# A change to a kernel

A Trainium2 kernel in raw Bass. Each change is traced through the code before it is run; then its result is given, and at the end why.

## The inputs

The reference program's inputs, by name, type and shape:

~~~text
x: float32 [128, 128, 384]
adj: float32 [128, 128, 128]
L0_gnn_Wl: float32 [2, 384, 384]
L0_gnn_bl: float32 [2, 384]
L0_gnn_Ws: float32 [2, 384, 384]
L0_gnn_bs: float32 [2, 384]
L0_gnn_Wr: float32 [2, 384, 384]
L0_gnn_br: float32 [2, 384]
L0_gnn_ln_w: float32 [2, 384]
L0_gnn_ln_b: float32 [2, 384]
L0_ffn_enc_w: float32 [384, 64]
L0_ffn_enc_b: float32 [64]
L0_ffn_sw_w: float32 [64, 8]
L0_ffn_sw_b: float32 [8]
L0_ffn_w1: float32 [8, 384, 64]
L0_ffn_b1: float32 [8, 64]
L0_ffn_w2: float32 [8, 64, 384]
L0_ffn_b2: float32 [8, 384]
~~~

## The kernel

This version passes the check below. Parts that the changes do not touch are left out, as marked.

~~~python
from contextlib import ExitStack
import numpy as np
import concourse.bass as bass
from concourse import mybir
F32 = mybir.dt.float32
F32R = mybir.dt.float32r
I32 = mybir.dt.int32
U32 = mybir.dt.uint32
ALU = mybir.AluOpType
ACT = mybir.ActivationFunctionType
AX_X = mybir.AxisListType.X
P = 128
# ... lines 13 to 18 left out
def build(nc, x, adj, Wl, bl, Ws, bs, Wr, br, ln_w, ln_b,
          enc_w, enc_b, sw_w, sw_b, w1, b1, w2, b2, out):
    B, S, D = x.shape
    L = Wl.shape[0]
    C = D // P
    E, _, R = w1.shape
    TOKENS = B * S
    T = 2
    TILE = T * P
    TILES = TOKENS // TILE + E
    CAP = TOKENS + TILE
    TAIL = E * CAP
    WORDS = D + 4
    SCALE, SHIFT, PROB, ID = D, D + 1, D + 2, D + 3
    BATCH = 4
    RING = 8
# ... lines 35 to 39 left out
    with ctx:
        def sb(name, shape, dt=F32, where=ctx):
            return where.enter_context(nc.sbuf_tensor(name, shape, dt))
        def sem(name):
            return ctx.enter_context(nc.semaphore(name))
# ... lines 45 to 47 left out
        bank = [ctx.enter_context(nc.psum_tensor(f"bank{k}", [P, 512], F32)) for k in range(8)]
        ident = sb("ident", [P, P])
        ident_r = sb("ident_r", [P, P], F32R)
        w1_all = sb("w1_all", [P, E, C, R])
        w2_top = sb("w2_top", [P, E, D], F32R)
        w2_bottom = sb("w2_bottom", [P, E, D], F32R)
        b1_col = sb("b1_col", [P, E])
        tile_row = sb("tile_row", [1, TILES], I32)
        expert_words = sb("expert_words", [1, TILES // RING], I32)
        again = sb("again", [P, TILES, T], I32)
# ... lines 58 to 72 left out
        with gnn_ctx:
# ... lines 74 to 81 left out
            def ring_sb(n, name, shape, dt=F32):
                return [sb(f"{name}{k}", shape, dt, gnn_ctx) for k in range(n)]
# ... lines 84 to 108 left out
            rows = sb("rows", [P, RING, WORDS], F32, gnn_ctx)
# ... lines 110 to 126 left out
            earlier = sb("earlier", [P, P], F32, gnn_ctx)
# ... lines 128 to 199 left out
            PART = P // BATCH
# ... lines 201 to 278 left out
            with nc.Block() as block:
                @block.sync
                def _(sp):
# ... lines 282 to 293 left out
                    def step(i, key):
                        if known(i + 3, 0, key + 3):
                            load_x(i + 3, (key + 3) % 2)
                        if known(i + 1, 0, key + 1):
                            load_adj(i + 1, (key + 1) % ADJS)
                        if known(i - LAG, 1, key):
                            load_residual(i - LAG)
# ... lines 301 to 339 left out
                def _(pe):
                    def turn_h(v, n):
# ... lines 342 to 348 left out
                        rows = h0 if l == 0 else h1[key % 2]
                        for c in range(C):
                            last = pe.transpose(hT_bank[:, c * P:(c + 1) * P], rows[:, c * P:(c + 1) * P], ident[:])
                        last.then_inc(hT_done, 1)
                    def project(o, l, m, k):
                        for c in range(C):
# ... lines 355 to 357 left out
                            last = pe.matmul(o, lo, w_hi(l, m, c), start=False, stop=(c == C - 1), skip_group_check=True)
                        return last
                    def own_products(u, n, k):
# ... lines 361 to 364 left out
                        for c in range(C):
# ... lines 366 to 369 left out
                            last = pe.matmul(own_bank[:], lo, own_w_hi, start=False, stop=(c == C - 1), skip_group_check=True)
# ... lines 371 to 419 left out
                    def logits(s, k, n):
                        pe.wait_ge(route_made, 1)
                        pe.wait_ge(hThi_ready, n)
                        for c in range(C):
                            for t in range(BATCH):
                                last = pe.matmul(logit_rows_of[t * PART:(t + 1) * PART, :], route_w[:, c, :],
# ... lines 426 to 446 left out
                    def make_router():
                        pe.wait_ge(const_in, 16 * CONST_LOADS)
                        for c in range(C):
                            last = pe.transpose(setup_bank[0:R, c * P:(c + 1) * P], enc_in[:, c, :], ident[:])
# ... lines 451 to 457 left out
                    def turn_weights(l):
                        pe.wait_ge(wt_in[l], 16 * 3)
                        for m in range(3):
                            for dc in range(C):
# ... lines 462 to 464 left out
                                for oc in range(C):
                                    last = pe.transpose(weight_banks[n % 3][:, oc * P:(oc + 1) * P],
# ... lines 467 to 476 left out
                    def step(i, key):
                        for half, u, _, v, t in slots(i, key):
                            n = passed(i)
                            if u:
                                n, odd = number(u, half)
                                project_left(u, n, odd)
                                project_right(u, n, odd)
                            turning = half == 1 and sample(i, key, TURN_LAG)
                            routed = half == 0 and sample(i, key, LOGIT_LAG)
                            counted = half == 1 and batch_end(i, key, PLACE_LAG)
                            scored = half == 1 and batch_end(i, key, LOGIT_LAG)
                            if routed:
                                pe.wait_ge(x1T_copied, routed[0] + 1)
                                if routed[1] % BATCH == BATCH - 1:
                                    logits(*routed, n + 2 if t else UNITS)
                            if counted:
                                places(*counted, n, u)
                            if turning:
                                turn_x1_first(*turning, n)
                            if scored:
                                turn_logits(*scored, n)
                            if u:
                                turn_delta(n)
                            if turning:
                                turn_x1_last(*turning, n + 2 if t else UNITS)
                            if t:
                                turn_h(t, n + 2)
                            if v:
                                own_products(v, n + 1, 1 - odd)
                            if u:
                                aggregate(n, odd)
                            if u and isinstance(i, int) and i == 0:
                                make_router()
# ... lines 510 to 530 left out
                def _(act):
# ... lines 532 to 572 left out
                    def high_right(n):
                        act.wait_ge(right_done, n + 1)
                        act.copy(right_hi[:], right_bank[:, 0:D]).then_inc(righthi_ready, 1)
                    def high_deltaT(n):
# ... lines 577 to 579 left out
                        act.copy(turned_hi[:], turned_bank[:, TURNED]).then_inc(deltaThi_ready, 1)
                    def take_logits(s, k):
# ... lines 582 to 584 left out
                        act.copy(logit_rows[:], logit_rows_of).then_inc(rows_taken, BATCH)
# ... lines 586 to 600 left out
                    def copy_x1T(s, k, n):
# ... lines 602 to 606 left out
                        act.copy(x1T[:, k % BATCH, 0:2 * P], turned_bank[:, TURNED_X1]).then_inc(x1T_copied, 1)
# ... lines 608 to 613 left out
                    def split_w2(e, copy):
                        if copy == 0:
# ... lines 616 to 618 left out
                            act.copy(w2_spare_top[e % 2][R:P, :], w2_top[R:P, e, :].bitcast(F32)).then_inc(w2_spare_made, 1)
# ... lines 620 to 624 left out
                        else:
                            act.wait_ge(w2_spare_made, 2 * (e + 1))
                            act.copy(w2_bottom[0:LOW, e, :], w2_bottom[0:LOW, e, :].bitcast(F32)).then_inc(w2_high_made, 1)
                    def high_weights(l):
                        for m in range(3):
                            for dc in range(C):
                                n = (l * 3 + m) * C + dc
                                act.wait_ge(wT_done, n + 1)
                                act.copy(w_hi(l, m, dc), weight_banks[n % 3][:, 0:D]).then_inc(wT_hi_made, 1)
                    def step(i, key):
                        for half, u, _, v, t in slots(i, key):
                            n = passed(i)
                            finished = half == 1 and sample(i, key, LAG + 1)
                            turned_over = half == 0 and sample(i, key, LOGIT_LAG)
                            routed = half == 0 and batch_end(i, key, LOGIT_LAG)
                            compared = half == 0 and batch_end(i, key, CHOICE_LAG)
                            if u:
                                n, odd = number(u, half)
                                seed_left(u, n)
                                seed_right(u, n)
                            if turned_over:
                                copy_x1T(*turned_over, n)
                            if u:
                                exponentials(n, odd)
                                if half == (0 if isinstance(i, int) and i < LAG else 1) and known(i + 2, 0, key + 2):
                                    normalise_x(i + 2, key % 2)
                                self_term(n, odd)
                            if v:
                                seed_own(v, n + 1, 1 - odd)
                            if w2_turn(i, half):
                                split_w2(*w2_turn(i, half))
                            if u:
                                high_left(n)
                            if finished:
                                relu(finished[0])
                            if u:
                                high_right(n)
                                high_deltaT(n)
                            if t:
                                copy_hT(n + 2, odd, t[1], routed)
                            elif routed:
                                take_logits(*routed)
                            if compared:
                                route_odds(compared[0])
# ... lines 669 to 683 left out
                def _(dve):
# ... lines 685 to 701 left out
                    def masked_sums(u, n, odd):
# ... lines 703 to 710 left out
                        dve.tensor_tensor_reduce(delta[:], score_bank[:, EXPO], adj_in[key % ADJS][:], 1.0, 0.0,
                                                 ALU.mult, ALU.add, sum_all[odd][:]).then_inc(delta_ready, 1)
                        dve.wait_ge(delta_ready, n + 1)
                        dve.tensor_tensor_reduce(diagonal[:], delta[:], ident[:], 1.0, 0.0,
                                                 ALU.mult, ALU.add, sum_own[odd][:]).then_inc(own_ready, 1)
                    def denominator(n, odd):
# ... lines 717 to 719 left out
                        dve.tensor_scalar(denom[odd][:], exp_sum[odd][:], DENOM_EPS, sum_all[odd][:, 0:1],
                                          ALU.mult, ALU.add).then_inc(denom_done, 1)
# ... lines 722 to 729 left out
                    def centre(w, n, odd):
                        dve.wait_ge(stats_done, n + 1)
                        o = ctx_banks[odd][:, 0:D]
                        dve.scalar_tensor_tensor(o, o, mv[odd][:, 0:1], gamma[:, w[1], :],
                                                 ALU.subtract, ALU.mult).then_inc(centred, 1)
                    def scale_shift(w, n, odd):
# ... lines 736 to 746 left out
                        dve.scalar_tensor_tensor(o, ctx_banks[odd][:, 0:D], out_scale[odd][:, 0:1], beta[:, l, :],
                                                 ALU.mult, ALU.add).then_inc(tail_done, 1)
# ... lines 749 to 756 left out
                    def low_deltaT(n):
# ... lines 758 to 760 left out
                        dve.tensor_tensor(turned_lo[:], turned_bank[:, TURNED], turned_hi[:].bitcast(F32),
                                          ALU.subtract).then_inc(deltaTlo_ready, 1)
                    def residual(s, k):
                        dve.wait_ge(relu_done, s + 1)
                        dve.wait_ge(xres_loaded, 16 * (s + 1))
                        if not isinstance(s, int) or s >= RING:
                            dve.wait_ge(scattered[k], 16 // RING * (s - k))
                        dve.tensor_tensor(rows[:, k, 0:D], tail_out[:], x_res[:], ALU.add).then_inc(x1_ready, 1)
                    def low_weights(l):
                        for m in range(3):
                            for dc in range(C):
                                n = (l * 3 + m) * C + dc
                                dve.wait_ge(wT_hi_made, n + 1)
                                dve.tensor_tensor(w_lo(l, m, dc), weight_banks[n % 3][:, 0:D],
                                                  w_hi(l, m, dc).bitcast(F32), ALU.subtract).then_inc(wT_lo_made, 1)
                    def x1_stats(s, k):
# ... lines 777 to 779 left out
                        dve.bn_stats(x1_bn[:], rows[:, k, 0:D]).then_inc(x1_bn_done, 1)
# ... lines 781 to 785 left out
                    def read_logits(s, k):
                        first = k - (BATCH - 1)
# ... lines 788 to 798 left out
                    def compare_logits(s):
# ... lines 800 to 805 left out
                        dve.tensor_tensor(below[:], neg_logits[:], lowest[:].unsqueeze(2).broadcast_to([P, BATCH, E]),
                                          ALU.subtract).then_inc(below_ready, BATCH)
                    def weigh(s, k):
                        first = k - (BATCH - 1)
                        dve.wait_ge(odds_ready, s + 1)
                        dve.tensor_reduce(odds_sum[:], odds[:], AX_X, ALU.add).then_inc(odds_sum_done, BATCH)
# ... lines 812 to 818 left out
                        dve.reciprocal(rows[:, first:first + BATCH, PROB], odds_sum[:]).then_inc(prob_ready, BATCH)
# ... lines 820 to 834 left out
                    def number_rows(s, k):
                        first = k - (BATCH - 1)
# ... lines 837 to 839 left out
                        dve.tensor_copy(row_words[:, first:first + BATCH, ID], ids[:]).then_inc(ids_done, BATCH)
                        dve.wait_ge(ids_done, s + 1)
                        dve.tensor_scalar(ids[:], ids[:], float(BATCH * P), None, ALU.add).then_inc(ids_moved, BATCH)
                    def destinations(s, k):
                        first = k - (BATCH - 1)
# ... lines 845 to 848 left out
                        dve.tensor_reduce(dest[:], placed[:], AX_X, ALU.add).then_inc(dest_done, BATCH)
                        dve.wait_ge(dest_done, s + 1)
                        dve.tensor_copy(dest_words[:, first:first + BATCH], dest[:]).then_inc(dest_ready, BATCH)
# ... lines 852 to 861 left out
                    def tile_table():
# ... lines 863 to 865 left out
                        dve.tensor_tensor(o["held"], ends_of[0:TILES, :], o["bases"], ALU.subtract).then_inc(table, 1)
                        dve.tensor_copy(o["ends"][:, 0:E], ends_of[0:TILES, :]).then_inc(table, 1)
# ... lines 868 to 871 left out
                        dve.tensor_scalar(o["rounded"], o["rough"], ROUNDER, None, ALU.add).then_inc(table, 1)
                        dve.wait_ge(table, 4)
                        dve.tensor_scalar(o["tiles_of"], o["rounded"], ROUNDER, None, ALU.subtract).then_inc(table, 1)
# ... lines 875 to 879 left out
                        dve.tensor_reduce(o["tiles_upto"], o["lower_tiles"], AX_X, ALU.add).then_inc(table, 1)
# ... lines 881 to 884 left out
                        dve.tensor_reduce(o["expert"], o["behind"], AX_X, ALU.add).then_inc(table, 1)
# ... lines 886 to 893 left out
                        dve.scalar_tensor_tensor(o["in_expert"], o["skip"], -float(TILE), o["straight"],
                                                 ALU.mult, ALU.add).then_inc(table, 1)
                        dve.wait_ge(table, 11)
                        dve.tensor_reduce(o["end"], o["own_end"], AX_X, ALU.add).then_inc(table, 1)
                        dve.wait_ge(table, 12)
                        dve.scalar_tensor_tensor(o["in_buckets"], o["expert"], float(CAP), o["in_expert"],
                                                 ALU.mult, ALU.add).then_inc(table, 1)
# ... lines 901 to 904 left out
                        dve.tensor_tensor(o["twice"], o["in_buckets"], o["row"], ALU.subtract).then_inc(table, 1)
# ... lines 906 to 909 left out
                        dve.tensor_reduce(experts_by_word[:], placed_experts[:].rearrange("a (b k) -> a b k", k=RING),
                                          AX_X, ALU.add).then_inc(table, 1)
# ... lines 912 to 919 left out
                    def constants():
                        for k in range(2):
                            dve.memset(own_seed[:, :, SLOT[k]], 0.0).then_inc(seed_cleared, 1)
                        dve.memset(w2_bottom[R:P, :, :].bitcast(F32), 0.0).then_inc(w2_cleared, 1)
# ... lines 924 to 932 left out
                        dve.tensor_copy(ident_r[:], ident[:]).then_inc(ident_r_made, 1)
                    def centre_encoder():
                        turned_enc = setup_bank[0:R, 0:C * P]
                        dve.wait_ge(encT_done, 1)
                        dve.tensor_reduce(enc_sum[:], turned_enc, AX_X, ALU.add).then_inc(enc_summed, 1)
# ... lines 938 to 940 left out
                        dve.tensor_scalar(encT[:], turned_enc.rearrange("r (c p) -> r c p", c=C), enc_mean[:, 0:1], None,
                                          ALU.subtract).then_inc(encT_made, 1)
# ... lines 943 to 951 left out
                    def step(i, key):
                        for half, u, w, v, _ in slots(i, key):
# ... lines 954 to 960 left out
                            if half == 0 and isinstance(i, int) and i < LAG:
# ... lines 962 to 983 left out
                            if half == 0 and known(i + 2, 0, key + 2) and not (isinstance(i, int) and i < LAG):
# ... lines 985 to 1006 left out
                    assert C == 3
# ... lines 1008 to 1014 left out
                    def first_steps(i, key):
                        step(i, key)
                        if isinstance(i, int) and i == 0:
                            dve.wait_ge(filled, 1)
                            dve.wait_ge(const_in, 16 * CONST_LOADS)
                            dve.tensor_scalar(encb_wide[:], ones[0:R, :], encb_col[:, 0:1], None, ALU.mult
# ... lines 1021 to 1026 left out
                def _(pool):
                    def split_hT(n, odd, l):
                        pool.wait_ge(hThi_ready, n + 1)
                        if not isinstance(n, int) or n > 1:
                            pool.wait_ge(right_done, n - 1)
                        pool.tensor_tensor(own_lo[:, l, :, SLOT[odd]], hT[:].rearrange("p (c t) -> p c t", c=C),
                                           own_hi[:, l, :, SLOT[odd]].bitcast(F32), ALU.subtract).then_inc(hTlo_ready, 1)
                    def x1_scale(s, k):
# ... lines 1035 to 1038 left out
                        pool.tensor_scalar(x1_t[:], x1_mv[:, 1:2], LN_INPUT_EPS, None, ALU.add).then_inc(x1_eps_added, 1)
                        pool.wait_ge(x1_eps_added, s + 1)
                        pool.tensor_tensor(rows[:, k, SCALE:SCALE + 1], x1_t[:], minus_half[:, 0:1], ALU.pow
# ... lines 1042 to 1044 left out
                        pool.tensor_scalar(rows[:, k, SHIFT:SHIFT + 1], x1_mv[:, 0:1], rows[:, k, SCALE:SCALE + 1], -1.0,
                                           ALU.mult, ALU.mult).then_inc(x1_scale_ready, 1)
                    def count(s, k):
# ... lines 1048 to 1057 left out
                        pool.tensor_tensor(now[:, 1:5, :], one_hot[:], carry.unsqueeze(1).broadcast_to([P, BATCH, E]),
                                           ALU.add).then_inc(first_added, BATCH)
                        pool.wait_ge(first_added, s + 1)
                        pool.tensor_tensor(now[:, 2:5, :], now[:, 2:5, :], one_hot[:, 0:3, :], ALU.add
                                           ).then_inc(second_added, BATCH)
                        pool.wait_ge(second_added, s + 1)
                        pool.tensor_tensor(now[:, 3:5, :], now[:, 3:5, :], one_hot[:, 0:2, :], ALU.add
                                           ).then_inc(third_added, BATCH)
                        pool.wait_ge(third_added, s + 1)
                        pool.tensor_tensor(now[:, 4:5, :], now[:, 4:5, :], one_hot[:, 0:1, :], ALU.add
                                           ).then_inc(counts_ready, BATCH)
                    def scatter(s, slot):
                        pool.wait_ge(dest_ready, s + 1)
                        pool.nop(nofuse=True)
                        pool.indirect_dma_start(
                            buckets, bass.IndirectOffsetOnAxis(ap=dest_words[:, slot:slot + 1].bitcast(U32), axis=0),
                            rows[:, slot, :], None
# ... lines 1075 to 1091 left out
                    def square_denominator(n, odd):
                        pool.wait_ge(denom_done, n + 1)
                        if not isinstance(n, int) or n > 1:
# ... lines 1095 to 1098 left out
                    def layer_scale(n, odd):
                        pool.wait_ge(stats_done, n + 1)
                        pool.wait_ge(denomsq_done, n + 1)
                        pool.tensor_tensor(var_e[odd][:], mv[odd][:, 1:2], denom_sq[odd][:], ALU.add
                                           ).then_inc(eps_added, 1)
                        pool.wait_ge(eps_added, n + 1)
                        if not isinstance(n, int) or n > 1:
# ... lines 1106 to 1108 left out
                    def x_scale(s):
# ... lines 1110 to 1113 left out
                        pool.tensor_scalar(ln1_t[:], ln1_mv[:, 1:2], LN_INPUT_EPS, None, ALU.add
# ... lines 1115 to 1122 left out
                    def step(i, key):
                        for half, u, w, _, t in slots(i, key):
                            if half == 0 and isinstance(i, int) and i < LAG:
                                x_scale(i + 2)
                            if w:
                                layer_scale(*number(w, 1 - half))
                            if u:
                                n, odd = number(u, half)
                                square_denominator(n, odd)
                            measured = half == 1 and sample(i, key, TURN_LAG)
                            chosen = half == 0 and batch_end(i, key, PLACE_LAG)
                            if chosen:
                                count(*chosen)
                            for s, k, slot in leaving(i, key, half):
                                scatter(s, slot)
                            if u:
                                cut_high(n)
                                cut_low(n)
                            if half == 0 and known(i + 2, 0, key + 2) and not (isinstance(i, int) and i < LAG):
                                x_scale(i + 2)
                            if measured:
                                x1_scale(*measured)
                            if t:
                                split_hT(n + 2, odd, t[1])
                    pool.memset(minus_half[:], -0.5)
                    pool.memset(ident[:], 0.0).then_inc(zeroed, 1)
                    pool.wait_ge(zeroed, 1)
                    pool.nop(nofuse=True)
                    pool.affine_select(out=ident[:], in_=ident[:], compare_op=ALU.not_equal, fill=1.0,
# ... lines 1152 to 1167 left out
                    pool.iota(ids[:], pattern=[[P, BATCH]], base=0, channel_multiplier=1,
                              allow_small_or_imprecise_dtypes=True).then_inc(ids_made, 1)
                    pool.wait_ge(pads_cleared, 1)
                    pool.iota(pads[:].bitcast(I32)[:, :, ID], pattern=[[1, T]], base=TOKENS, channel_multiplier=T
                              ).then_inc(pads_made, 1)
                    for name, pattern, base, by_partition in (
                            ("bases", [[CAP, E]], FRONT, 0), ("experts", [[1, E + 1]], 0, 0), ("number", [[1, 1]], 0, 1),
                            ("straight", [[1, 1]], FRONT, TILE), ("lower", [[1, E], [-1, E]], 0, 0), ("position", [[1, T]], 0, T)):
                        pool.iota(per_tile[name][:], pattern=pattern, base=base, channel_multiplier=by_partition,
                                  allow_small_or_imprecise_dtypes=True).then_inc(row_consts, 1)
                    pool.wait_ge(row_consts, 6)
                    pool.nop(nofuse=True)
                    pool.tensor_scalar(per_tile["lower"][:], per_tile["lower"][:], 0.0, None, ALU.is_ge
                                       ).then_inc(route_consts_made, 1)
                    steps(pool, step)
        ffn_ctx = ExitStack()
# ... lines 1184 to 1234 stand in the diff
                        sp.wait_ge(scattered[k], 16 * (B // RING))
# ... lines 1236 to 1376 stand in the diff
                    for k in range(GELUS):
                        for row in (HIGH, LOW):
                            dve.memset(gelu_bottom[k][row:row + 1, :].bitcast(F32), 1.0).then_inc(ones_set, 1)
# ... lines 1380 to 1395 stand in the diff
                            pool.nop(nofuse=True)
# ... lines 1397 to 1409 stand in the diff
_INS = ["x", "adj", "L0_gnn_Wl", "L0_gnn_bl", "L0_gnn_Ws", "L0_gnn_bs", "L0_gnn_Wr", "L0_gnn_br",
        "L0_gnn_ln_w", "L0_gnn_ln_b", "L0_ffn_enc_w", "L0_ffn_enc_b", "L0_ffn_sw_w", "L0_ffn_sw_b",
        "L0_ffn_w1", "L0_ffn_b1", "L0_ffn_w2", "L0_ffn_b2"]
_OUTS = [((128, 128, 384), "float32")]
def kernel(**inputs):
    import numpy as _np
    import concourse.bacc as _bacc
    from concourse import mybir as _mybir
    from concourse.bass_utils import run_bass_kernel_spmd as _run
    nc = _bacc.Bacc("TRN2", target_bir_lowering=False, num_devices=1)
    arrays, args = {}, []
    for name in _INS:
        a = _np.ascontiguousarray(inputs[name])
        arrays[f"in_{name}_dram"] = a
        args.append(nc.dram_tensor(f"in_{name}_dram", a.shape, _mybir.dt.from_np(a.dtype), kind="ExternalInput").ap())
    for i, (shape, dtype) in enumerate(_OUTS):
# ... lines 1426 to 1431 left out
~~~

## The check

Each version is built for the chip and then run in the instruction-level simulator with its race detector on. The run must end, and the outputs must be finite and agree with the reference within bounds. A version can fail by a data race, a semaphore race, a deadlock, NaN or inf, wrong values, a read of memory that it has not written, or a refusal by the build. The simulator fills memory that was never written with NaN and refuses most reads of bytes that still belong to an earlier tile.

## Change 1, to the kernel above

~~~diff
--- before.py
+++ after.py
@@ -1184,51 +1184,52 @@
         with ffn_ctx:
             def ring_sb(n, name, shape, dt=F32):
                 return [sb(f"{name}{k}", shape, dt, ffn_ctx) for k in range(n)]
-            OUT_RING = 4
-            tok = ring_sb(RING, "tok", [P, T, WORDS])
-            n2_rows = ring_sb(2, "n2_rows", [P, T, D])
+            OUT_RING, HELD = 4, 12
+            assert TILES % HELD == 0
+            tok = ring_sb(HELD, "tok", [P, T, WORDS])
+            n2_rows = ring_sb(3, "n2_rows", [P, T, D])
             n2T = ring_sb(2, "n2T", [P, C, TILE])
-            w1_pick = ring_sb(2, "w1_pick", [P, C, 2, R])
-            b1_pick = ring_sb(2, "b1_pick", [P, 1])
+            w1_pick = ring_sb(3, "w1_pick", [P, C, 2, R])
+            b1_pick = ring_sb(3, "b1_pick", [P, 1])
             gelu_out = ring_sb(2, "gelu_out", [P, TILE])
             gelu_top = ring_sb(4, "gelu_top", [P, TILE], F32R)
             gelu_bottom = ring_sb(4, "gelu_bottom", [P, TILE], F32R)
             out_rows = ring_sb(OUT_RING, "out_rows", [P, T, D])
-            row_ids = ring_sb(RING, "row_ids", [P, T], I32)
-            tok_loaded = [sem(f"tok_loaded{k}") for k in range(RING)]
+            row_ids = ring_sb(HELD, "row_ids", [P, T], I32)
+            tok_loaded = [sem(f"tok_loaded{k}") for k in range(HELD)]
             stored = [sem(f"stored{k}") for k in range(OUT_RING)]
             ids_kept = sem("ids_kept")
             ones_set = sem("ones_set")
-            n2_act_ready, n2_dve_ready, turned, first_copied, last_copied = map(sem, (
-                "n2_act_ready", "n2_dve_ready", "turned", "first_copied", "last_copied"))
-            w1_picked, b1_picked, hidden_done, gelu_ready, gelu_top_ready, gelu_bottom_ready = map(sem, (
-                "w1_picked", "b1_picked", "hidden_done", "gelu_ready", "gelu_top_ready", "gelu_bottom_ready"))
-            y_done, y_ready = sem("y_done"), sem("y_ready")
-            turn_banks = ((bank[0], bank[1]), (bank[2], bank[3]))
-            hidden_banks = (bank[4], bank[5])
-            y_banks = (bank[6], bank[7])
-            OUTPUT, GELUS, DEPTH = 4, 4, 5
+            n2_act_ready, n2_dve_ready, first_copied, last_copied = map(sem, (
+                "n2_act_ready", "n2_dve_ready", "first_copied", "last_copied"))
+            w1_picked, b1_picked, gelu_ready, gelu_top_ready, gelu_bottom_ready = map(sem, (
+                "w1_picked", "b1_picked", "gelu_ready", "gelu_top_ready", "gelu_bottom_ready"))
+            products_done, y_ready = sem("products_done"), sem("y_ready")
+            turn_banks = ((bank[0][:, 0:2 * TILE], bank[1][:, 0:TILE]), (bank[2][:, 0:2 * TILE], bank[1][:, TILE:2 * TILE]))
+            hidden_banks = (bank[3][:, 0:TILE], bank[3][:, TILE:2 * TILE])
+            y_banks = ((bank[4], bank[5]), (bank[6], bank[7]))
+            TURN, COPY, HIDDEN, GELU, SPLIT, OUTPUT, DEPTH = 1, 2, 3, 4, 5, 6, 7
+            GELUS = 4
             def tiles(eng, step):
                 for i in range(TILES + DEPTH):
-                    step(i, i % RING)
+                    step(i)
             def read_words(eng):
                 return [eng.value_load(expert_words[0:1, b:b + 1], min_val=0, max_val=(1 << BITS * RING) - 1)
                         for b in range(TILES // RING)]
             def expert_in(words, j):
                 return (words[j // RING] >> (BITS * (j % RING))) & (E - 1)
             def there(j):
-                return not isinstance(j, int) or 0 <= j < TILES
-            def past(j, n):
-                return not isinstance(j, int) or j >= n
+                return 0 <= j < TILES
             with nc.Block() as block:
                 @block.sync
                 def _(sp):
-                    def load(j, k):
+                    def load(j):
+                        k = j % HELD
                         row = sp.value_load(tile_row[0:1, j:j + 1], min_val=0, max_val=TAIL)
-                        if past(j, RING):
-                            sp.wait_ge(y_ready, T * (j - RING) + T)
+                        if j >= HELD:
+                            sp.wait_ge(y_ready, T * (j - HELD) + T)
                             sp.nop(nofuse=True)
-                            sp.wait_ge(ids_kept, j - RING + 1)
+                            sp.wait_ge(ids_kept, j - HELD + 1)
                         sp.dma_start(tok[k][:], buckets[bass.ds(row, TILE), :].rearrange("(p t) w -> p t w", t=T)
                                      ).then_inc(tok_loaded[k], 16)
                     for k in range(RING):
@@ -1236,141 +1237,145 @@
                     sp.wait_ge(pads_stored, 16 * (E + 1))
                     sp.wait_ge(tiles_ready, 1)
                     for j in range(TILES):
-                        load(j, j % RING)
+                        load(j)
                     for k in range(OUT_RING):
                         sp.wait_ge(stored[k], 16 * T * (TILES // OUT_RING))
                 @block.tensor
                 def _(pe):
-                    def turn(j, k):
+                    def turn(j):
                         pe.wait_ge(n2_act_ready, j + 1)
                         pe.wait_ge(n2_dve_ready, j + 1)
-                        if past(j, 2):
+                        if j >= 2:
                             pe.wait_ge(first_copied, j - 1)
                             pe.wait_ge(last_copied, j - 1)
-                        first, last_bank = turn_banks[k % 2]
+                        first, last_bank = turn_banks[j % 2]
                         for c in range(C):
-                            o = first[:, c * TILE:(c + 1) * TILE] if c < 2 else last_bank[:, 0:TILE]
+                            o = first[:, c * TILE:(c + 1) * TILE] if c < 2 else last_bank
                             for t in range(T):
                                 last = pe.transpose(o[:, t * P:(t + 1) * P],
-                                                    n2_rows[k % 2][:, t, c * P:(c + 1) * P], ident[:])
-                        last.then_inc(turned, 1)
-                    def hidden(j, k):
+                                                    n2_rows[j % 3][:, t, c * P:(c + 1) * P], ident[:])
+                        return last
+                    def hidden(j):
                         pe.wait_ge(w1_picked, j + 1)
                         pe.wait_ge(first_copied, j + 1)
                         pe.wait_ge(last_copied, j + 1)
-                        if past(j, 2):
+                        if j >= 2:
                             pe.wait_ge(gelu_ready, j - 1)
-                        o = hidden_banks[k % 2][:, 0:TILE]
                         for c in range(C):
-                            last = pe.matmul(o, w1_pick[k % 2][:, c, :, :].rearrange("p h r -> p (h r)"),
-                                             n2T[k % 2][:, c, :], start=(c == 0), stop=(c == C - 1))
-                        last.then_inc(hidden_done, 1)
-                    def output(j, k):
+                            last = pe.matmul(hidden_banks[j % 2], w1_pick[j % 3][:, c, :, :].rearrange("p h r -> p (h r)"),
+                                             n2T[j % 2][:, c, :], start=(c == 0), stop=(c == C - 1))
+                        return last
+                    def output(j):
                         e = expert_in(words, j)
                         pe.wait_ge(gelu_top_ready, j + 1)
                         pe.wait_ge(gelu_bottom_ready, j + 1)
                         for t in range(T):
-                            if past(j, 1):
-                                pe.wait_ge(y_ready, T * (j - 1) + t + 1)
-                            o, rows = y_banks[t][:, 0:D], slice(t * P, (t + 1) * P)
-                            pe.matmul(o, gelu_top[k % GELUS][:, rows], w2_top[:, e, :], start=True, stop=False)
-                            pe.matmul(o, gelu_bottom[k % GELUS][:, rows], w2_bottom[:, e, :], start=False, stop=True
-                                      ).then_inc(y_done, 1)
-                    def step(i, k):
-                        if there(i - 1):
-                            turn(i - 1, k - 1)
-                        if there(i - 2):
-                            hidden(i - 2, k - 2)
+                            if j >= 2:
+                                pe.wait_ge(y_ready, T * (j - 2) + t + 1)
+                            o, rows = y_banks[j % 2][t][:, 0:D], slice(t * P, (t + 1) * P)
+                            pe.matmul(o, gelu_top[j % GELUS][:, rows], w2_top[:, e, :], start=True, stop=False)
+                            last = pe.matmul(o, gelu_bottom[j % GELUS][:, rows], w2_bottom[:, e, :], start=False, stop=True)
+                        return last
+                    def step(i):
+                        if there(i - TURN):
+                            last = turn(i - TURN)
+                        if there(i - HIDDEN):
+                            last = hidden(i - HIDDEN)
                         if there(i - OUTPUT):
-                            output(i - OUTPUT, (k - OUTPUT) % RING)
+                            last = output(i - OUTPUT)
+                        if TURN <= i < TILES + OUTPUT:
+                            last.then_inc(products_done, 1)
                     pe.wait_ge(tiles_ready, 2)
                     words = read_words(pe)
                     pe.wait_ge(ones_set, 3 * GELUS)
                     tiles(pe, step)
                 @block.scalar
                 def _(act):
-                    def normalise(j, k):
-                        act.wait_ge(tok_loaded[k], 16 // RING * (j - k) + 16)
-                        if past(j, 2):
-                            act.wait_ge(turned, j - 1)
-                        act.activation(n2_rows[k % 2][:, 0, :], tok[k][:, 0, 0:D], ACT.Identity,
+                    def normalise(j):
+                        k = j % HELD
+                        act.wait_ge(tok_loaded[k], 16 * (j // HELD) + 16)
+                        if j >= 3:
+                            act.wait_ge(products_done, j - 3 + TURN)
+                        act.activation(n2_rows[j % 3][:, 0, :], tok[k][:, 0, 0:D], ACT.Identity,
                                        bias=tok[k][:, 0, SHIFT:SHIFT + 1], scale=tok[k][:, 0, SCALE:SCALE + 1]
                                        ).then_inc(n2_act_ready, 1)
-                    def pick_w1(j, k):
+                    def pick_w1(j):
                         e = expert_in(words, j)
-                        if past(j, 2):
-                            act.wait_ge(hidden_done, j - 1)
-                        act.copy(w1_pick[k % 2][:], w1_all[:, e, :, :].unsqueeze(2).broadcast_to([P, C, 2, R])
+                        if j >= 3:
+                            act.wait_ge(products_done, j - 3 + HIDDEN)
+                        act.copy(w1_pick[j % 3][:], w1_all[:, e, :, :].unsqueeze(2).broadcast_to([P, C, 2, R])
                                  ).then_inc(w1_picked, 1)
-                        if past(j, 2):
-                            act.wait_ge(gelu_ready, j - 1)
-                        act.copy(b1_pick[k % 2][:], b1_col[:, bass.ds(e, 1)]).then_inc(b1_picked, 1)
-                    def copy_first(j, k):
-                        act.wait_ge(turned, j + 1)
-                        if past(j, 2):
-                            act.wait_ge(hidden_done, j - 1)
-                        act.copy(n2T[k % 2][:, 0:2, :].rearrange("p c t -> p (c t)"), turn_banks[k % 2][0][:, 0:2 * TILE]
+                        if j >= 3:
+                            act.wait_ge(gelu_ready, j - 2)
+                        act.copy(b1_pick[j % 3][:], b1_col[:, bass.ds(e, 1)]).then_inc(b1_picked, 1)
+                    def copy_first(j):
+                        act.wait_ge(products_done, j + TURN)
+                        if j >= 2:
+                            act.wait_ge(products_done, j - 2 + HIDDEN)
+                        act.copy(n2T[j % 2][:, 0:2, :].rearrange("p c t -> p (c t)"), turn_banks[j % 2][0]
                                  ).then_inc(first_copied, 1)
-                    def gelu(j, k):
-                        act.wait_ge(hidden_done, j + 1)
+                    def gelu(j):
+                        act.wait_ge(products_done, j + HIDDEN)
                         act.wait_ge(b1_picked, j + 1)
-                        if past(j, 2):
+                        if j >= 2:
                             act.wait_ge(gelu_top_ready, j - 1)
                             act.wait_ge(gelu_bottom_ready, j - 1)
-                        act.activation(gelu_out[k % 2][:], hidden_banks[k % 2][:, 0:TILE], ACT.Gelu,
-                                       bias=b1_pick[k % 2][:, 0:1]).then_inc(gelu_ready, 1)
-                    def step(i, k):
+                        act.activation(gelu_out[j % 2][:], hidden_banks[j % 2], ACT.Gelu,
+                                       bias=b1_pick[j % 3][:, 0:1]).then_inc(gelu_ready, 1)
+                    def step(i):
                         if there(i):
-                            normalise(i, k)
-                        if there(i - 1):
-                            pick_w1(i - 1, k - 1)
-                            copy_first(i - 1, k - 1)
-                        if there(i - 2):
-                            gelu(i - 2, k - 2)
+                            normalise(i)
+                        if there(i - COPY):
+                            pick_w1(i - COPY)
+                            copy_first(i - COPY)
+                        if there(i - GELU):
+                            gelu(i - GELU)
                     act.wait_ge(tiles_ready, 2)
                     words = read_words(act)
                     tiles(act, step)
                 @block.vector
                 def _(dve):
-                    def normalise(j, k):
-                        dve.wait_ge(tok_loaded[k], 16 // RING * (j - k) + 16)
-                        if past(j, 2):
-                            dve.wait_ge(turned, j - 1)
-                        dve.tensor_scalar(n2_rows[k % 2][:, 1, :], tok[k][:, 1, 0:D], tok[k][:, 1, SCALE:SCALE + 1],
+                    def normalise(j):
+                        k = j % HELD
+                        dve.wait_ge(tok_loaded[k], 16 * (j // HELD) + 16)
+                        if j >= 3:
+                            dve.wait_ge(products_done, j - 3 + TURN)
+                        dve.tensor_scalar(n2_rows[j % 3][:, 1, :], tok[k][:, 1, 0:D], tok[k][:, 1, SCALE:SCALE + 1],
                                           tok[k][:, 1, SHIFT:SHIFT + 1], ALU.mult, ALU.add).then_inc(n2_dve_ready, 1)
-                    def copy_last(j, k):
-                        dve.wait_ge(turned, j + 1)
-                        if past(j, 2):
-                            dve.wait_ge(hidden_done, j - 1)
-                        dve.tensor_copy(n2T[k % 2][:, 2, :], turn_banks[k % 2][1][:, 0:TILE]).then_inc(last_copied, 1)
-                    def gelu_high(j, k):
+                    def copy_last(j):
+                        dve.wait_ge(products_done, j + TURN)
+                        if j >= 2:
+                            dve.wait_ge(products_done, j - 2 + HIDDEN)
+                        dve.tensor_copy(n2T[j % 2][:, 2, :], turn_banks[j % 2][1]).then_inc(last_copied, 1)
+                    def gelu_high(j):
                         dve.wait_ge(gelu_ready, j + 1)
-                        if past(j, GELUS):
-                            dve.wait_ge(y_done, T * (j - GELUS) + T)
-                        dve.tensor_copy(gelu_top[k % GELUS][:], gelu_out[k % 2][:]).then_inc(gelu_top_ready, 1)
-                    def gelu_low(j, k):
+                        if j >= GELUS:
+                            dve.wait_ge(products_done, j - GELUS + OUTPUT)
+                        dve.tensor_copy(gelu_top[j % GELUS][:], gelu_out[j % 2][:]).then_inc(gelu_top_ready, 1)
+                    def gelu_low(j):
                         dve.wait_ge(gelu_top_ready, j + 1)
-                        dve.tensor_tensor(gelu_bottom[k % GELUS][0:R, :], gelu_out[k % 2][0:R, :],
-                                          gelu_top[k % GELUS][0:R, :].bitcast(F32), ALU.subtract
+                        dve.tensor_tensor(gelu_bottom[j % GELUS][0:R, :], gelu_out[j % 2][0:R, :],
+                                          gelu_top[j % GELUS][0:R, :].bitcast(F32), ALU.subtract
                                           ).then_inc(gelu_bottom_ready, 1)
-                    def combine(j, k):
+                    def combine(j):
+                        k, n = j % HELD, j % OUT_RING
+                        dve.wait_ge(products_done, j + OUTPUT)
                         for t in range(T):
-                            dve.wait_ge(y_done, T * j + t + 1)
-                            if past(j, OUT_RING) and t == 0:
-                                dve.wait_ge(stored[k % OUT_RING], 16 * T // OUT_RING * (j - OUT_RING - k % OUT_RING) + 16 * T)
-                            dve.scalar_tensor_tensor(out_rows[k % OUT_RING][:, t, :], y_banks[t][:, 0:D],
+                            if j >= OUT_RING and t == 0:
+                                dve.wait_ge(stored[n], 16 * T * (j // OUT_RING))
+                            dve.scalar_tensor_tensor(out_rows[n][:, t, :], y_banks[j % 2][t][:, 0:D],
                                                      tok[k][:, t, PROB:PROB + 1], tok[k][:, t, 0:D],
                                                      ALU.mult, ALU.add).then_inc(y_ready, 1)
-                    def step(i, k):
+                    def step(i):
+                        if there(i):
+                            normalise(i)
+                        if there(i - SPLIT):
+                            gelu_high(i - SPLIT)
+                            gelu_low(i - SPLIT)
+                        if there(i - COPY):
+                            copy_last(i - COPY)
                         if there(i - DEPTH):
-                            combine(i - DEPTH, (k - DEPTH) % RING)
-                        if there(i):
-                            normalise(i, k)
-                        if there(i - 1):
-                            copy_last(i - 1, k - 1)
-                        if there(i - 2):
-                            gelu_high(i - 2, k - 2)
-                            gelu_low(i - 2, k - 2)
+                            combine(i - DEPTH)
                     for k in range(GELUS):
                         dve.memset(gelu_bottom[k][HIGH:P, :].bitcast(F32), 0.0).then_inc(ones_set, 1)
                     dve.wait_ge(ones_set, GELUS)
@@ -1380,16 +1385,16 @@
                     tiles(dve, step)
                 @block.gpsimd
                 def _(pool):
-                    def keep_ids(j, k):
-                        pool.wait_ge(tok_loaded[k], 16 // RING * (j - k) + 16)
-                        if past(j, RING):
-                            pool.wait_ge(stored[k % OUT_RING], 16 * T // OUT_RING * (j - RING - k % OUT_RING) + 16 * T)
+                    def keep_ids(j):
+                        k = j % HELD
+                        pool.wait_ge(tok_loaded[k], 16 * (j // HELD) + 16)
+                        if j >= HELD:
+                            pool.wait_ge(stored[j % OUT_RING], 16 * T * ((j - HELD) // OUT_RING + 1))
                         pool.nop(nofuse=True)
-                        pool.tensor_tensor(row_ids[k][:], tok[k][:, :, ID].bitcast(I32),
-                                           again[:, j, :] if isinstance(j, int) else
-                                           again[:, bass.ds(j, 1), :].rearrange("p a t -> p (a t)"), ALU.add
+                        pool.tensor_tensor(row_ids[k][:], tok[k][:, :, ID].bitcast(I32), again[:, j, :], ALU.add
                                            ).then_inc(ids_kept, 1)
-                    def store(j, k):
+                    def store(j):
+                        k, n = j % HELD, j % OUT_RING
                         pool.wait_ge(ids_kept, j + 1)
                         for t in range(T):
                             pool.wait_ge(y_ready, T * j + t + 1)
@@ -1397,13 +1402,13 @@
                             pool.indirect_dma_start(
                                 out.rearrange("b s d -> (b s) d"),
                                 bass.IndirectOffsetOnAxis(ap=row_ids[k][:, t:t + 1].bitcast(U32), axis=0),
-                                out_rows[k % OUT_RING][:, t, :], None, bounds_check=last_token, oob_is_err=False
-                            ).then_inc(stored[k % OUT_RING], 16)
-                    def step(i, k):
-                        if there(i - 2):
-                            keep_ids(i - 2, (k - 2) % RING)
+                                out_rows[n][:, t, :], None, bounds_check=last_token, oob_is_err=False
+                            ).then_inc(stored[n], 16)
+                    def step(i):
+                        if there(i - SPLIT):
+                            keep_ids(i - SPLIT)
                         if there(i - DEPTH):
-                            store(i - DEPTH, (k - DEPTH) % RING)
+                            store(i - DEPTH)
                     pool.wait_ge(tiles_ready, 2 + T)
                     last_token = pool.snap(TOKENS - 1)
                     tiles(pool, step)
~~~

### Trace

1. Hunks in order.
   - Declarations: `HELD = 12` slots for `tok`, `row_ids` and `tok_loaded`. `n2_rows`, `w1_pick` and `b1_pick` go from 2 to 3. `turned`, `hidden_done` and `y_done` become `products_done`.
   - Banks: the turn banks are 0 and 2 plus halves of bank 1, hidden uses halves of bank 3, and y uses banks 4 to 7.
   - Lags: TURN 1, COPY 2, HIDDEN 3, GELU 4, SPLIT 5, OUTPUT 6, DEPTH 7.
   - `load`: reuse distance 12.
   - Tensor engine: one increment per step.
   - Scalar, vector and gpsimd: thresholds and lags.

2. Sizes. `"p h r -> p (h r)"` feeding a `[P, TILE]` hidden output implies 2R = 128, so R = 64. TOKENS is 16384 and TILE is 256, so TILES = 64 + E. With E = 8 that is 72, divisible by 8, 4 and 12, so the assert holds. Packing RING indices into one word and masking with `E - 1` fit 8. A `tok` slot is 2*388*4 = 3104 bytes, so four more add 12416. `n2_rows` adds 3072 and `w1_pick` 1536. The printed FFN tensors reach about 80 KB and the printed persistent ones about 33 KB, far below 208 KiB. Semaphores rise by 4 - 3 + 1 = 2. The full count is in omitted lines.

3. Does `products_done` count steps correctly? `if TURN <= i < TILES + OUTPUT: last.then_inc(products_done, 1)` fires at i = 1, 2, ..., 77, so the value after step i is i. turn(j) runs in step j+1, hidden(j) in j+3 and output(j) in j+6. The thresholds j+TURN, j+HIDDEN and j+OUTPUT match. At i = 1 `last` comes from turn(0). At i = 77 it comes from output(71). The TensorE page in the Trainium skill says that matmuls complete in program order, so an increment on the step's last product covers its earlier ones.

4. Can the steps deadlock? Take step i.
   - Tensor turn(i-1) needs normalise(i-1) and the copies of i-3, which both belong to step i-1 elsewhere.
   - hidden(i-3) needs pick and copies of i-3 (step i-1) and gelu(i-5) (step i-1).
   - output(i-6) needs the split of i-6 (step i-1) and combine(i-8) (step i-1).
   - Scalar copy_first(i-2) and gelu(i-4) need count i-1. gelu also needs the split of i-6, vector step i-1.
   - Vector gelu_high(i-5) needs gelu(i-5), scalar step i-1. combine(i-7) needs count i-1.
   
   Every edge points at an earlier step. load(12) needs combine(0) at vector step 7 and keep_ids(0) at pool step 5. Normalise(12) comes later, so no cycle forms.

5. SBUF reuse, trip j = 12.
   - `n2_rows[0]`: `products_done >= 10`, which is turn(9) done. That is the previous user.
   - `w1_pick[0]`: waits 12, hidden(9) done. `b1_pick[0]`: `gelu_ready >= 10`, gelu(9) done.
   - `n2T[0]`: waits 13, hidden(10) done.
   - `gelu_out[0]`: both split counts at 11, tile 10 done.
   - `gelu_top[0]`: waits 8-4... corrected with j = 12: 12 - 4 + 6 = 14, output(8) done.
   - `tok[0]`: `y_ready >= 2` and `ids_kept >= 1` cover combine(0) and keep_ids(0). Normalise(0) precedes combine(0) through the product chain.

6. DMA counts. `tok_loaded[0]` for j = 12 is waited at 32, the second load. For the last tile, 71, slot 11 waits 16*5+16 = 96, its sixth load. combine(12) waits `stored[0] >= 96`, tiles 0, 4 and 8. keep_ids(12) waits 32*(0+1) = 32 on `stored[0]`, tile 0. Could tile 4's increments satisfy that wait early? combine(4) waits for 32 before its `y_ready`, and store(4) waits for `y_ready`, so tile 4's stores start only after tile 0's landed. The final wait of 32*18 = 576 equals 18 tiles of two DMAs.

7. y banks. output(j) writes `y_banks[j % 2][t]` after `y_ready >= 2(j-2)+t+1`, so combine(j-2, t) has read that bank. Tile j-1 lies in the other pair. No bank there is both written and read at one time.

8. Bank 1: may turn(j) write one half while the vector engine reads the other? `turn_banks` puts even tiles in `bank[1][:, 0:TILE]` and odd ones in `bank[1][:, TILE:2 * TILE]`. Take turn(3), tensor step 4. It waits `n2_act_ready >= 4`, `n2_dve_ready >= 4`, `first_copied >= 2` and `last_copied >= 2`. The last covers copy_last(1) only. copy_last(2) sits in vector step 4, after normalise(4) there; the count `n2_dve_ready >= 4` covers normalise(3) in step 3. copy_last(2) waits `products_done >= 3`, the end of tensor step 3. After that both turn(3) and copy_last(2) may run: TensorE writes bank 1, columns 256 to 511, while VectorE reads bank 1, columns 0 to 255, on all partitions. No wait orders them either way. The smallest case is turn(1) against copy_last(0): turn(1) has no copy wait at all, since `if j >= 2` skips it, and copy_last(0) waits only for count 1.

9. Do disjoint columns make that safe? The PSUM page of the Trainium skill states that a TensorE write and a VectorE or ScalarE access in one bank and quadrant at the same time is a collision even at disjoint columns, and that ordering must be by bank and quadrant. So step 8 is an unordered bank conflict. The before version kept each parity in its own bank, with `(bank[0], bank[1]), (bank[2], bank[3])`, so this overlap did not exist.

10. Bank 3 by the same test. hidden(3), tensor step 6, waits `gelu_ready >= 2`, which covers gelu(1). Its `w1_picked >= 4` and `first_copied >= 4` are scalar step 5, while gelu(2) is scalar step 6 and waits `products_done >= 5`. So hidden(3) writes columns 256 to 511 while gelu(2) may read columns 0 to 255 of bank 3. A second unordered pair, repeated to the last tile. `start=(c == 0)` clears accumulate bits over the bank, but the neighbour's group is already stopped and its data stays, so the values themselves are not altered by that clear.

11. Remaining operands. Slices of bank views are plain column ranges, 512 fp32 at most. Gpsimd touches only `tok`, `again` and `row_ids` in SBUF. `gelu_bottom` keeps its memsets in `ones_set` before use. The banks are not handed over inside the block in any other way.

12. Weighing. Counts, rings, reuse and progress all close. What remains are two bank-sharing pairs without ordering, the first at turn(1) against copy_last(0) in bank 1, the next in bank 3. They lie on the plain path of every run, and a check that orders PSUM by bank should report them early. The doubt is whether the detector compares whole banks or only bytes. In the printed router code, `logits` waits for `hThi_ready` although its printed operand `route_w` has no visible tie to that copy, which hints at bank-level care, but the lines that would prove it are left out. The forecast is a PSUM bank conflict reported as a data race.

Verdict before the run: it fails with a data race (chance of passing: 27 in 100).

### Result

The version failed with a data race.

~~~text
PsumBankConflict: PSUM bank conflict (core 0): DVE READ(bank1) and the earlier PE WRITE(bank1) both use PSUM bank 1, partitions 0-31, and nothing orders them: the earlier instruction is PE instruction #10419 and engine DVE is only synchronized with PE instructions through #10413.
Prior Instruction I-47928 :  PE Matmult out=[dt.float32@bank1_set+384:[[512, 128], [1, 128]]] in=[dt.float32@ident_set:[[128, 128], [1, 128]], dt.float32@n2_rows1_set+640:[[768, 128], [1, 128]]] start_tensor_calc=True stop_tensor_calc=True is_transpose=True tile_size=(128, 128) tile_position=(0, 0)  update:S[products_done]++1
Current Instruction I-52710 : DVE TensorCopy wait:S[products_done]>=1 out=[dt.float32@n2T0_set+512:[[768, 128], [1, 256]]] in=[dt.float32@bank1_set:[[512, 128], [1, 256]]]  update:S[last_copied]++1
~~~

## Trying a fix

Step 8 found it: `bank1_set+384` from `n2_rows1_set+640` is turn(1)'s last transpose, PE #10419; `products_done>=1` synchronizes copy_last(0)'s DVE read only through PE #10413. Step 10's bank 3 pair is the same slip. Each write must wait for tile j-1's read.

~~~diff
--- before.py
+++ after.py
@@ -1248,5 +1248,6 @@
                         if j >= 2:
                             pe.wait_ge(first_copied, j - 1)
-                            pe.wait_ge(last_copied, j - 1)
+                        if j >= 1:
+                            pe.wait_ge(last_copied, j)
                         first, last_bank = turn_banks[j % 2]
                         for c in range(C):
@@ -1260,6 +1261,6 @@
                         pe.wait_ge(first_copied, j + 1)
                         pe.wait_ge(last_copied, j + 1)
-                        if j >= 2:
-                            pe.wait_ge(gelu_ready, j - 1)
+                        if j >= 1:
+                            pe.wait_ge(gelu_ready, j)
                         for c in range(C):
                             last = pe.matmul(hidden_banks[j % 2], w1_pick[j % 3][:, c, :, :].rearrange("p h r -> p (h r)"),
~~~

turn(j) now follows copy_last(j-1), and hidden(j) follows gelu(j-1), so neither shared bank has a write beside a read. The new risk is a cycle: tensor step i now waits for vector and scalar work of step i. That work needs `products_done` only up to i-1 and other engines' step i-1, so progress holds. No memory or semaphore is added. A fault hidden behind the first stop remains the main doubt. Chance of passing: 88 in 100.

The patched version passed the check.

The run confirms that both waits build, end and give right values, though it was not run on a chip. Bank 3's conflict was never reported, and no run tested its wait alone. The patch cures the fault but adds more order than needed: the wait on `last_copied` also holds `turn(j)`'s first four transposes, which write bank 0 or 2. It gives up each shared bank's write-read overlap between neighbouring tiles; `y_banks` needs no mending.

## Why change 1 failed

The deciding rule is in the Trainium skill's PSUM page: two engines must not use one bank and quadrant at once, even at disjoint columns. Before the change, each parity of turn and hidden tiles had banks of its own, so a wait at distance two covered every earlier read of the bank being written.

On a chip, overlap raises `PSUM_COLLISION` and colliding reads mostly return wrong data. Not run on a chip.

The trace in hindsight. The forecast of the failure was right, by the real cause. Step 8 decided it and names the exact pair; step 9 supplies the rule.

Step 4 has a false sentence, "Every edge points at an earlier step". `store(i - DEPTH)` waits on `y_ready` from `combine(i - DEPTH)` in the same step i; no cycle follows. Step 11's sentence that gpsimd touches only `tok`, `again` and `row_ids` in SBUF is false too: the indirect DMAs that it issues in `store` read `out_rows` as well. This does not bear on the fault.

The result settles step 12's doubt: the check reports the conflict although the columns are disjoint. Step 10's bank 3 pair follows from the code. Step 2's E = 8 was inferred, its semaphore total rests on left-out lines, and step 12's remark on `logits` was a guess.

To carry over. When double buffers are packed as column halves of one PSUM bank, check that any two accesses from different engines to the same bank and quadrant are ordered, one way or the other, whichever half each touches. A wait at distance two covers the writer's own half, but not tile j-1's read of the other half.
